# A change to a kernel

A Trainium2 kernel in raw Bass. Each change is traced through the code before it is run; then its result is given, and at the end why.

## The inputs

The reference program's inputs, by name, type and shape:

~~~text
x: float32 [3327, 256]
adj: float32 [3327, 3327]
L0_gnn_W_sa: float32 [256, 256]
L0_gnn_a_sa: float32 [1, 512]
L0_gnn_W_gcnb: float32 [256, 256]
L0_gnn_b_gcnb: float32 [256]
L0_gnn_Wa: float32 [1, 512]
L0_gnn_ba: float32 [1]
L0_gnn_Wb: float32 [1, 512]
L0_gnn_bb: float32 [1]
L1_gnn_W: float32 [256, 256]
L1_gnn_b: float32 [256]
L2_gnn_W1: float32 [128, 256]
L2_gnn_b1: float32 [128]
L2_gnn_W2: float32 [256, 128]
L2_gnn_b2: float32 [256]
L3_gnn_W: float32 [256, 256]
L3_gnn_b: float32 [256]
~~~

## The kernel

This version passes the check below. Parts that the changes do not touch are left out, as marked.

~~~python
from contextlib import ExitStack
import concourse.bass as bass
from concourse import mybir
ALU = mybir.AluOpType
ACT = mybir.ActivationFunctionType
F32 = mybir.dt.float32
F16 = mybir.dt.float16
F8 = mybir.dt.float8e4
U8 = mybir.dt.uint8
P = 128
N = 3327
NT = -(-N // P)
PAIRS = NT // 2
D = 256
KC = D // P
HALF = NT // 2
EPS_LN = 1e-5
EPS_ATT = 1e-5
SLOPE = 0.01
SY = 256.0
SAB = 32.0
SM = SAB * SAB
TINY = 1e-30
TRANSPOSE0_AT, PROJECT0_AT = 2, 6
TRANSPOSE_AT, PROJECT_AT = 19, 24
GA = D
ONE = D + 2
WT = D + 3
WTP = D + 4
WM = D + 1
WMP = D + 2
SMALL = 6
WG = D + SMALL
def resnorm_gnn_kernel(nc, adjT, x_rows, x_cols, W_sa, a_sa, W_gcnb, b_gcnb, gate_cols, gate_bias,
                       W1g, b1g, W2a, b2a, W2bT, b2b, W3T, b3, out):
    scratch8 = nc.dram_tensor("adj8", [NT * P * NT * P], U8, kind="Internal").ap()
    a_rows = nc.dram_tensor("a_rows", [NT, P], F32, kind="Internal").ap()
    with ExitStack() as ctx:
        def sb(name, shape, dt):
            return ctx.enter_context(nc.sbuf_tensor(name, shape, dt))
        def ps(name, shape):
            return ctx.enter_context(nc.psum_tensor(name, shape, F32))
        def sem(name):
            return ctx.enter_context(nc.semaphore(name))
        ya = sb("ya", [P, NT, 2, WTP], F16)
        yb = sb("yb", [P, NT, 2, D], F16)
        ym = sb("ym", [P, NT, 2, WMP], F16)
        xres = sb("xres", [P, NT, D], F32)
# ... lines 49 to 51 left out
        adj8 = sb("adj8_sb", [P, 2, NT * P], F8)
        prod = sb("prod", [P, 2, HALF * P], F32)
        mhi = sb("mhi", [P, 2, NT * P], F16)
        mlo = sb("mlo", [P, 2, NT * P], F16)
        a_bc = sb("a_bc", [P, 2, P], F32)
        wh = sb("wh", [P, KC, D], F32)
        wg = sb("wg", [P, KC, WG], F32)
        w1 = sb("w1", [P, KC, D], F32)
        wc = sb("wc", [P, KC, D], F32)
        w3 = sb("w3", [P, KC, D], F32)
        w2a_sb = sb("w2a_sb", [P, D], F32)
        w2b_sb = sb("w2b_sb", [P, D], F32)
        b1col = sb("b1col", [P, 1], F32)
        b1rep = sb("b1rep", [P, P], F32)
        asa_bc = sb("asa_bc", [P, 2, D], F32)
        bg_bc = sb("bg_bc", [P, D], F32)
        b1_bc = sb("b1_bc", [P, D], F32)
        bc_bc = sb("bc_bc", [P, D], F32)
        b3_bc = sb("b3_bc", [P, D], F32)
        gate_bc = sb("gate_bc", [P, 2], F32)
        ident = sb("ident", [P, P], F32)
        ident16 = sb("ident16", [P, P], F16)
        minus_half = sb("minus_half", [P, 3], F32)
        xT = sb("xT", [P, 2, KC, P], F32)
        xn = sb("xn", [P, 2, D], F32)
        small = sb("small", [P, 2, SMALL], F32)
        ds = sb("ds", [P, 2, 1], F32)
        own = sb("own", [P, 2, 6], F32)
        den = sb("den", [P, 3], F32)
# ... lines 81 to 83 left out
        yscale = sb("yscale", [P, 2, 1], F32)
# ... lines 85 to 89 left out
        hb = asa_bc[:, 0, :]
# ... lines 91 to 93 left out
        pow_out = sb("pow_out", [P, 2, 3], F32)
        sum_ps = [ps(f"sum_ps{u}", [P, 512]) for u in range(2)]
        att_ps = [ps(f"att_ps{u}", [P, 512]) for u in range(2)]
        tr_ps = ps("tr_ps", [P, KC, P])
        pj_ps = ps("pj_ps", [P, 512])
        idle_ps = ps("idle_ps", [P, 512])
        weights_in = sem("weights_in")
        late_in = sem("late_in")
        x_in = sem("x_in")
# ... lines 103 to 106 left out
        comb_done = sem("comb_done")
        comb_saved = sem("comb_saved")
        xT_in = [sem(f"xT_in{u}") for u in range(2)]
        first_proj = sem("first_proj")
        small_ready = sem("small_ready")
        exps_ready = sem("exps_ready")
        ab_ready = sem("ab_ready")
        ds_ready = sem("ds_ready")
        first_hi = sem("first_hi")
        first_lo = sem("first_lo")
        a_out = sem("a_out")
        vec = sem("vec")
        adj32_in = [sem(f"adj32_in{u}") for u in range(2)]
# ... lines 120 to 123 left out
        mlo_ready = sem("mlo_ready")
# ... lines 125 to 127 left out
        agg_done = sem("agg_done")
# ... lines 129 to 139 left out
        xT_ready = sem("xT_ready")
        projected = sem("projected")
        hb_ready = sem("hb_ready")
# ... lines 143 to 146 left out
        result_out = [sem(f"result_out{u}") for u in range(2)]
        def wait(eng, s, value):
            if not (isinstance(value, int) and value <= 0):
                eng.wait_ge(s, value)
        def count(l, t):
            return l * NT + t + 1
        start_reg = {}
        def tile_of(eng, t):
            start = t * (P * NT * P)
            if not isinstance(t, int):
                if eng not in start_reg:
                    start_reg[eng] = eng.alloc_register("tile_start")
                eng.reg_mov(start_reg[eng], start)
                start = eng.snap(start_reg[eng])
            return scratch8[bass.ds(start, P * NT * P)].rearrange("(p f) -> p f", p=P)
        y_of = [ya, yb, ya, yb]
        w_of = [None, w1, wc, w3]
        block = ctx.enter_context(nc.Block())
        @block.sync
        def _(sp):
            sp.dma_start(wh[:], W_sa).then_inc(weights_in, 16)
            sp.dma_start(wg[:, :, 0:D], W_gcnb).then_inc(weights_in, 16)
            sp.dma_start(wg[:, :, D:D + 4], gate_cols).then_inc(weights_in, 16)
            sp.dma_start(asa_bc[:], a_sa.partition_broadcast(P)).then_inc(weights_in, 16)
            sp.dma_start(gate_bc[:], gate_bias.partition_broadcast(P)).then_inc(weights_in, 16)
            def load_adj32(t, u, p):
                wait(sp, cast_done, t - 1)
                wait(sp, mask_done, 2 * (t - 1))
                sp.dma_start(adj32[:, u, :], adjT[t]).then_inc(adj32_in[u], 16)
            def load_xT(t, u):
                wait(sp, first_proj, t - 1)
                sp.dma_start(xT[:, u], x_cols[t]).then_inc(xT_in[u], 16)
            def store_a(t):
                sp.wait_ge(ab_ready, t + 1)
                sp.dma_start(a_rows[t].rearrange("(p a) -> p a", a=1), abcols[:, t, 0:1]).then_inc(a_out, 16)
            load_xT(0, 0)
            load_xT(1, 1)
            sp.dma_start(w2a_sb[:], W2a).then_inc(late_in, 16)
            sp.dma_start(w2b_sb[:], W2bT).then_inc(late_in, 16)
            sp.dma_start(b1col[:], b2a).then_inc(late_in, 16)
            sp.dma_start(bc_bc[:], b2b.partition_broadcast(P)).then_inc(late_in, 16)
            sp.dma_start(w1[:], W1g).then_inc(late_in, 16)
            sp.dma_start(w3[:], W3T).then_inc(late_in, 16)
            sp.dma_start(bg_bc[:], b_gcnb.partition_broadcast(P)).then_inc(late_in, 16)
            sp.dma_start(b1_bc[:], b1g.partition_broadcast(P)).then_inc(late_in, 16)
            sp.dma_start(b3_bc[:], b3.partition_broadcast(P)).then_inc(late_in, 16)
            load_adj32(0, 0, 0)
            load_adj32(1, 1, 0)
            sp.dma_start(xres[:], x_rows).then_inc(x_in, 16)
            with sp.Fori(1, PAIRS) as p:
                for u in range(2):
                    store_a(2 * p + u - 2)
                    load_xT(2 * p + u, u)
            for t in range(NT - 2, NT):
                store_a(t)
            def load_a(t, u):
                wait(sp, prod_ready, 2 * (t - 1))
                sp.dma_start(a_bc[:, u, :], a_rows[t].partition_broadcast(P)).then_inc(a_in[u], 16)
            sp.wait_ge(a_out, 16 * NT)
            load_a(0, 0)
            load_a(1, 1)
            def layer0(t, u, p, ahead=True):
                dst = tile_of(sp, t)
                sp.wait_ge(cast_done, t + 1)
                sp.dma_start(dst, adj8[:, u, :].bitcast(U8)).then_inc(adj8_out[u], 16)
                if ahead:
                    load_a(t + 2, u)
                    load_adj32(t + 2, u, p + 1)
# ... lines 215 to 219 left out
            for u in range(2):
                sp.wait_ge(adj8_out[u], 16 * PAIRS)
            for l in range(1, 4):
                with sp.Fori(0, PAIRS) as p:
                    for u in range(2):
                        t = 2 * p + u
                        src = tile_of(sp, t)
                        sp.wait_ge(agg_done, count(l, t - 2))
                        sp.dma_start(adj8[:, u, :].bitcast(U8), src).then_inc(adj8_in[u], 16)
        @block.scalar
        def _(act):
            def first(t, u):
                act.wait_ge(small_ready, t + 1)
                nc.scalar.activation(abcols[:, t, :], small[:, u, 4:6], ACT.Exp,
                                     scale=-(1.0 - SLOPE))
                nc.scalar.activation(cols[:, t, 0:2], small[:, u, 4:6], ACT.Exp,
                                     scale=-SLOPE).then_inc(exps_ready, 1)
                nc.scalar.activation(ya[:, t, 0, 0:ONE], sum_ps[u][:, 0:ONE], ACT.Copy,
                                     scale=SY)
                act.wait_ge(ds_ready, t + 1)
                nc.scalar.activation(ym[:, t, 0, 0:D], att_ps[u][:, 0:D], ACT.Copy,
                                     scale=ds[:, u, :]).then_inc(first_hi, 1)
            with act.Fori(0, PAIRS) as p:
                for u in range(2):
                    first(2 * p + u, u)
            def wait_for_cast(t, u, p):
                act.wait_ge(adj32_in[u], 16 * (p + 1))
                wait(act, agg_done, t - 1)
                wait(act, adj8_out[u], 16 * p)
            def cast(t, u):
                nc.scalar.copy(adj8[:, u, :], adj32[:, u, :], saturate=False).then_inc(cast_done, 1)
            def high_part(t, u, h):
                act.wait_ge(mask_done, 2 * t + h + 1)
                if h == 0:
                    wait(act, agg_done, t - 1)
                nc.scalar.copy(mhi[:, u, h * HALF * P:(h + 1) * HALF * P],
                               prod[:, h, :]).then_inc(mhi_ready, 1)
            def epilogue0(t, v):
                act.wait_ge(gate_in, t + 1)
                nc.scalar.activation(gates[:, v, :], gates[:, v, :], ACT.Sigmoid).then_inc(gate_out, 1)
                act.wait_ge(coef_ready, t + 1)
                nc.scalar.activation(t3[:], att_ps[v][:, 0:D], ACT.Copy,
                                     scale=coef[:, v, :]).then_inc(att_scaled, 1)
                act.wait_ge(z_ready, t + 1)
                nc.scalar.activation(sg[:], z[:], ACT.Sigmoid).then_inc(sig_ready, 1)
            def next_rows(l, t, v):
                act.wait_ge(transposed, count(l, t))
                nc.scalar.copy(xT[:, v], tr_ps[:]).then_inc(xT_ready, 1)
                act.wait_ge(projected, count(l, t))
                dst = y_of[l + 1][:, t, 0, 0:D]
                if l < 2:
                    act.wait_ge(yscale_ready, count(l, t))
                if l == 0:
                    nc.scalar.activation(dst, pj_ps[:, 0:D], ACT.Copy,
                                         scale=yscale[:, v, :]).then_inc(hi_ready, 1)
                elif l == 1:
                    act.wait_ge(hb_ready, t + 1)
                    nc.scalar.activation(dst, hb, ACT.Copy, scale=yscale[:, v, :]).then_inc(hi_ready, 1)
                else:
                    act.wait_ge(hb_ready, NT + t + 1)
                    nc.scalar.activation(dst, hb, ACT.Copy, scale=SY).then_inc(hi_ready, 1)
            def window0(t, u, p, ahead=True):
                v = 1 - u
                has_prev = not (isinstance(t, int) and t == 0)
                if ahead:
                    wait_for_cast(t + 1, v, p + u)
                if has_prev:
                    epilogue0(t - 1, v)
                if ahead:
                    cast(t + 1, v)
                    high_part(t + 1, v, 0)
                if has_prev:
                    next_rows(0, t - 1, v)
                if ahead:
                    high_part(t + 1, v, 1)
            wait_for_cast(0, 0, 0)
            cast(0, 0)
            high_part(0, 0, 0)
            high_part(0, 0, 1)
# ... lines 299 to 312 left out
        def _(pool):
# ... lines 314 to 322 left out
            def product(t, u, h, p):
                if h == 0:
                    pool.wait_ge(a_in[u], 16 * (p + 1))
                wait(pool, mlo_ready, 2 * (t - 1) + h + 1)
                wait(pool, mhi_ready, 2 * (t - 1) + h + 1)
                b = abcols[:, h * HALF:(h + 1) * HALF, 1:2].broadcast_to([P, HALF, P])
                a = a_bc[:, u:u + 1, :].broadcast_to([P, HALF, P])
                nc.gpsimd.tensor_tensor(prod[:, h, :].rearrange("p (j i) -> p j i", i=P), a, b,
                                        ALU.mult).then_inc(prod_ready, 1)
            def power(l, t, v):
                n = 3 if l == 0 else 1
                pool.wait_ge(var_ready, count(l, t))
                nc.gpsimd.tensor_tensor(pow_out[:, v, 0:n], pow_in[:, v, 0:n], minus_half[:, 0:n],
                                        ALU.pow).then_inc(pow_ready, 1)
            def save_x(l, t, v):
                pool.wait_ge(x_ready, count(l, t))
                nc.gpsimd.tensor_copy(xres[:, t, :], xn[:, v, :]).then_inc(x_saved, 1)
            def window0(t, u, p, ahead=2):
                v = 1 - u
                if not (isinstance(t, int) and t == 0):
                    power(0, t - 1, v)
                if ahead >= 1:
                    product(t + 1, v, 1, p + u)
                if not (isinstance(t, int) and t == 0):
                    save_x(0, t - 1, v)
                if ahead >= 2:
                    product(t + 2, u, 0, p + 1)
# ... lines 350 to 362 left out
            for l in range(1, 4):
                with pool.Fori(0, PAIRS) as p:
                    for v in range(2):
# ... lines 366 to 369 left out
                        else:
                            pool.wait_ge(x_ready, count(l, t))
                            pool.dma_start(out[t], xn[:, v, :]).then_inc(result_out[v], 16)
            for v in range(2):
                pool.wait_ge(result_out[v], 16 * PAIRS)
        @block.vector
        def _(dve):
            done = [0]
            def link(ins):
                done[0] = done[0] + 1
                ins.then_inc(vec, 1)
            def linked():
                dve.wait_ge(vec, done[0])
            dve.wait_ge(weights_in, 16 * 5)
            for c in range(KC):
                for side in range(2):
                    nc.vector.tensor_tensor_reduce(
                        out=(t1, t3, z, sg)[2 * c + side][:], in0=wh[:, c, :], in1=asa_bc[:, side, :], scale=1.0, scalar=0.0,
                        op0=ALU.mult, op1=ALU.add,
                        accum_out=wg[:, c, D + 4 + side:D + 5 + side]).then_inc(proj_cols_made, 1)
            def first(t, u):
                dve.wait_ge(first_proj, t + 1)
                nc.vector.tensor_copy(small[:, u, :], sum_ps[u][:, D:WG]).then_inc(small_ready, 1)
                dve.wait_ge(exps_ready, t + 1)
                nc.vector.tensor_scalar(ds[:, u, :], cols[:, t, 1:2], SY, None, ALU.mult).then_inc(ds_ready, 1)
                nc.vector.tensor_scalar(abcols[:, t, :], abcols[:, t, :], SAB, None, ALU.mult).then_inc(ab_ready, 1)
                nc.vector.tensor_tensor(cols[:, t, 2:4], small[:, u, 2:4], gate_bc[:], ALU.add)
                dve.wait_ge(ds_ready, t + 1)
                link(nc.vector.tensor_copy(ym[:, t, 0, D:WM], ds[:, u, :]))
                dve.wait_ge(first_hi, t + 1)
                nc.vector.scalar_tensor_tensor(ya[:, t, 1, 0:ONE], sum_ps[u][:, 0:ONE], SY, ya[:, t, 0, 0:ONE],
                                               ALU.mult, ALU.subtract)
                linked()
                nc.vector.tensor_tensor(ym[:, t, 1, D:WM], ds[:, u, :], ym[:, t, 0, D:WM], ALU.subtract)
                nc.vector.scalar_tensor_tensor(ym[:, t, 1, 0:D], att_ps[u][:, 0:D], ds[:, u, :], ym[:, t, 0, 0:D],
                                               ALU.mult, ALU.subtract).then_inc(first_lo, 1)
            with dve.Fori(0, PAIRS) as p:
                for u in range(2):
                    done[0] = 2 * p + u
                    first(2 * p + u, u)
            done[0] = NT
            dve.wait_ge(late_in, 16 * 9)
            link(nc.vector.memset(b1rep[:], 1.0))
            linked()
            nc.vector.tensor_scalar(b1rep[:], b1rep[:], b1col[:], None, ALU.mult).then_inc(comb_ready, 1)
            dve.wait_ge(comb_done, 1)
            nc.vector.tensor_copy(wc[:, 0, :], sum_ps[0][:, 0:D]).then_inc(comb_saved, 1)
            nc.vector.tensor_copy(wc[:, 1, :], sum_ps[1][:, 0:D]).then_inc(comb_saved, 1)
            nc.vector.tensor_tensor(bc_bc[:], att_ps[0][:, 0:D], bc_bc[:], ALU.add).then_inc(comb_saved, 1)
            base0 = NT + 1
            def attention(t, u, h, p):
                dve.wait_ge(prod_ready, 2 * t + h + 1)
                if h == 0:
                    dve.wait_ge(adj32_in[u], 16 * (p + 1))
                part = slice(h * HALF * P, (h + 1) * HALF * P)
                nc.vector.scalar_tensor_tensor(prod[:, h, :], prod[:, h, :], SM, adj32[:, u, part],
                                               ALU.min, ALU.mult).then_inc(mask_done, 1)
                dve.wait_ge(mhi_ready, 2 * t + h + 1)
                nc.vector.tensor_tensor(mlo[:, u, part], prod[:, h, :], mhi[:, u, part],
                                        ALU.subtract).then_inc(mlo_ready, 1)
            def layernorm(l, t, v):
                link(nc.vector.bn_stats(stats[:, 0:6], xs[:, v, :]))
                linked()
                nc.vector.tensor_copy(stats[:, 6:7], stats[:, 0:1])
                link(nc.vector.bn_aggr(mean_var[:, v, :], stats[:, 0:6]))
                linked()
                nc.vector.tensor_scalar(pow_in[:, v, 0:1], mean_var[:, v, 1:2], EPS_LN, None,
                                        ALU.add).then_inc(var_ready, 1)
                dve.wait_ge(pow_ready, count(l, t))
                if l in (1, 2):
                    wait(dve, transposed, count(l, t - 2))
                    wait(dve, x_saved, count(l, t - 2))
                nc.vector.tensor_scalar(xn[:, v, :], xs[:, v, :], mean_var[:, v, 0:1], pow_out[:, v, 0:1],
                                        ALU.subtract, ALU.mult).then_inc(x_ready, 1)
            LINKS0 = 8
            def epilogue0(t, v):
                done[0] = base0 + LINKS0 * t
                T, M = sum_ps[v], att_ps[v]
                link(nc.vector.tensor_copy(own[:, v, 0:4], cols[:, t, 0:4]))
                dve.wait_ge(agg_done, t + 1)
                linked()
                nc.vector.scalar_tensor_tensor(gates[:, v, :], T[:, GA:GA + 2], 1.0 / SY, own[:, v, 2:4],
                                               ALU.mult, ALU.add).then_inc(gate_in, 1)
                link(nc.vector.tensor_scalar(den[:, 0:1], M[:, D:WM], own[:, v, 0:1], EPS_ATT * SM * SY,
                                             ALU.mult, ALU.add))
                linked()
                link(nc.vector.reciprocal(den[:, 1:2], den[:, 0:1]))
                link(nc.vector.scalar_tensor_tensor(t1[:], T[:, 0:D], 1.0 / SY, bg_bc[:], ALU.mult, ALU.add))
                dve.wait_ge(gate_out, t + 1)
                linked()
                nc.vector.scalar_tensor_tensor(coef[:, v, :], den[:, 1:2], own[:, v, 0:1], gates[:, v, 0:1],
                                               ALU.mult, ALU.mult).then_inc(coef_ready, 1)
                nc.vector.tensor_scalar(pow_in[:, v, 1:2], T[:, ONE:WT], TINY, None, ALU.max)
                nc.vector.tensor_scalar(pow_in[:, v, 2:3], T[:, ONE:WT], 1.0, TINY, ALU.add, ALU.max)
                link(nc.vector.tensor_scalar(den[:, 2:3], T[:, ONE:WT], 0.0, None, ALU.is_gt))
                dve.wait_ge(att_scaled, t + 1)
                nc.vector.scalar_tensor_tensor(z[:], t1[:], gates[:, v, 1:2], t3[:],
                                               ALU.mult, ALU.add).then_inc(z_ready, 1)
                dve.wait_ge(sig_ready, t + 1)
                if isinstance(t, int) and t == 0:
                    dve.wait_ge(x_in, 16)
                link(nc.vector.tensor_tensor(xs[:, v, :], sg[:], xres[:, t, :], ALU.add))
                linked()
                layernorm(0, t, v)
                nc.vector.tensor_tensor(cols[:, t, 4:5], pow_out[:, v, 1:2], den[:, 2:3], ALU.mult)
                nc.vector.tensor_copy(cols[:, t, 5:6], pow_out[:, v, 2:3])
                nc.vector.scalar_tensor_tensor(yscale[:, v, :], pow_out[:, v, 1:2], SY, den[:, 2:3],
                                               ALU.mult, ALU.mult).then_inc(yscale_ready, 1)
            def rows(l, t, v):
                y = y_of[l + 1]
                dve.wait_ge(projected, count(l, t))
                if l < 2:
                    dve.wait_ge(yscale_ready, count(l, t))
                if l == 0:
                    dve.wait_ge(hi_ready, count(l, t))
                    nc.vector.scalar_tensor_tensor(y[:, t, 1, 0:D], pj_ps[:, 0:D], yscale[:, v, :],
                                                   y[:, t, 0, 0:D], ALU.mult, ALU.subtract).then_inc(lo_ready, 1)
                else:
                    nc.vector.tensor_tensor(hb, pj_ps[:, 0:D], (bc_bc if l == 1 else b3_bc)[:],
                                            ALU.add).then_inc(hb_ready, 1)
                    dve.wait_ge(hi_ready, count(l, t))
                    nc.vector.scalar_tensor_tensor(y[:, t, 1, 0:D], hb, yscale[:, v, :] if l == 1 else SY,
                                                   y[:, t, 0, 0:D], ALU.mult, ALU.subtract).then_inc(lo_ready, 1)
            LINKS, LINKS3 = 5, 3
            def epilogue(l, t, v):
                done[0] = base0 + LINKS0 * NT + LINKS * (NT * (l - 1) + t)
                A = sum_ps[v]
                link(nc.vector.tensor_copy(own[:, v, 4:6], cols[:, t, 4:6]))
                linked()
                if l == 1:
                    link(nc.vector.tensor_scalar(escale[:, v, :], own[:, v, 4:5], 1.0 / SY, None, ALU.mult))
                    nc.vector.tensor_scalar(yscale[:, v, :], own[:, v, 5:6], SY, None,
                                            ALU.mult).then_inc(yscale_ready, 1)
                else:
                    link(nc.vector.tensor_scalar(escale[:, v, :], own[:, v, 5:6], 1.0 / SY, None, ALU.mult))
                linked()
                dve.wait_ge(agg_done, count(l, t))
                wait(dve, x_saved, count(l - 1, t))
                if l == 1:
                    nc.vector.scalar_tensor_tensor(t1[:], A[:, 0:D], escale[:, v, :], b1_bc[:],
                                                   ALU.mult, ALU.add).then_inc(sum_read, 1)
                    dve.wait_ge(sum_read, t + 1)
                    link(nc.vector.scalar_tensor_tensor(xs[:, v, :], t1[:], 0.0, xres[:, t, :], ALU.max, ALU.add))
                else:
                    link(nc.vector.scalar_tensor_tensor(xs[:, v, :], A[:, 0:D], escale[:, v, :],
                                                        xres[:, t, :], ALU.mult, ALU.add))
                linked()
                layernorm(l, t, v)
            def epilogue3(t, v, p):
                done[0] = base0 + LINKS0 * NT + LINKS * NT * 2 + LINKS3 * t
                dve.wait_ge(agg_done, count(3, t))
                dve.wait_ge(x_ready, count(3, t - 2))
                dve.wait_ge(x_saved, count(2, t))
                link(nc.vector.scalar_tensor_tensor(xs[:, v, :], sum_ps[v][:, 0:D], 1.0 / SY, xres[:, t, :],
                                                    ALU.mult, ALU.add))
                linked()
                wait(dve, result_out[v], 16 * p)
                if isinstance(t, int):
                    dve.wait_ge(transposed, count(2, NT - 1))
                    dve.wait_ge(x_saved, count(2, NT - 1))
                layernorm(3, t, v)
            def window0(t, u, p, ahead=True):
                v = 1 - u
                has_prev = not (isinstance(t, int) and t == 0)
                if has_prev:
                    epilogue0(t - 1, v)
                if ahead:
                    attention(t + 1, v, 0, p + u)
                if has_prev:
                    rows(0, t - 1, v)
                if ahead:
                    attention(t + 1, v, 1, p + u)
            attention(0, 0, 0, 0)
# ... lines 543 to 548 left out
            for u in range(2):
                window0(NT - 2 + u, u, PAIRS - 1, ahead=(u == 0))
            epilogue0(NT - 1, 1)
            rows(0, NT - 1, 1)
            def turn(l, p, first=False):
                for v in range(2):
                    t = 2 * p + v
                    if l < 3:
                        epilogue(l, t, v)
                    else:
                        epilogue3(t, v, p)
                    if l < 3 and not (first and v == 0):
                        rows(l, t - 1, 1 - v)
            for l in range(1, 4):
                turn(l, 0, True)
                with dve.Fori(1, PAIRS) as p:
                    turn(l, p)
                if l < 3:
                    rows(l, NT - 1, 1)
        @block.tensor
        def _(pe):
            pe.wait_ge(weights_in, 16 * 5)
            pe.wait_ge(proj_cols_made, 2 * KC)
            def first(t, u, p):
                pe.wait_ge(xT_in[u], 16 * (p + 1))
                wait(pe, first_lo, t - 1)
                for c in range(KC):
                    nc.tensor.matmul(sum_ps[u][:, 0:WG], xT[:, u, c, :], wg[:, c, :],
                                     start=(c == 0), stop=(c == KC - 1))
                for c in range(KC):
                    last = nc.tensor.matmul(att_ps[u][:, 0:D], xT[:, u, c, :], wh[:, c, :],
                                            start=(c == 0), stop=(c == KC - 1))
                last.then_inc(first_proj, 1)
            for u in range(2):
                first(u, u, 0)
            with pe.Fori(1, PAIRS) as p:
                for u in range(2):
                    first(2 * p + u, u, p)
            pe.wait_ge(comb_ready, 1)
            pe.wait_ge(late_in, 16 * 9)
            pe.wait_ge(first_lo, NT)
            for c in range(KC):
                nc.tensor.matmul(sum_ps[c][:, 0:D], w2a_sb[:, c * P:(c + 1) * P], w2b_sb[:], start=True, stop=True)
            nc.tensor.matmul(att_ps[0][:, 0:D], b1rep[:], w2b_sb[:], start=True, stop=True).then_inc(comb_done, 1)
            pe.wait_ge(comb_saved, 3)
            pe.wait_ge(ident_made, 4)
            def transpose(l, t, v):
                pe.wait_ge(x_ready, count(l, t))
                wait(pe, xT_ready, count(l, t) - 1)
                for c in range(KC):
                    last = nc.tensor.transpose(tr_ps[:, c, :], xn[:, v, c * P:(c + 1) * P], ident[:])
                last.then_inc(transposed, 1)
            def project(l, t, v):
                pe.wait_ge(xT_ready, count(l, t))
                wait(pe, lo_ready, count(l, t) - 1)
                for c in range(KC):
                    last = nc.tensor.matmul(pj_ps[:, 0:D], xT[:, v, c, :], w_of[l + 1][:, c, :],
                                            start=(c == 0), stop=(c == KC - 1))
                last.then_inc(projected, 1)
            def window0(t, u):
                v = 1 - u
                has_prev = not (isinstance(t, int) and t == 0)
                wait(pe, x_ready, t - 1)
                pe.wait_ge(cast_done, t + 1)
                for j in range(NT):
                    if j % HALF == 0:
                        pe.wait_ge(mlo_ready, 2 * t + j // HALF + 1)
                    hi, lo = mhi[:, u, j * P:(j + 1) * P], mlo[:, u, j * P:(j + 1) * P]
                    nc.tensor.matmul(att_ps[u][:, 0:WM], hi, ym[:, j, 0, 0:WM], start=(j == 0), stop=False)
                    nc.tensor.matmul(att_ps[u][:, 0:WM], hi, ym[:, j, 1, 0:WM], start=False, stop=False)
                    nc.tensor.matmul(att_ps[u][:, 0:WM], lo, ym[:, j, 0, 0:WM], start=False, stop=(j == NT - 1))
                for j in range(NT):
                    if has_prev and j == TRANSPOSE0_AT:
                        transpose(0, t - 1, v)
                    if has_prev and j == PROJECT0_AT:
                        project(0, t - 1, v)
                    w = adj8[:, u, j * P:(j + 1) * P]
                    nc.tensor.matmul(sum_ps[u][:, 0:WT], w, ya[:, j, 0, 0:WT], start=(j == 0), stop=False)
                    last = nc.tensor.matmul(sum_ps[u][:, 0:ONE], w, ya[:, j, 1, 0:ONE], start=False,
                                            stop=(j == NT - 1))
                last.then_inc(agg_done, 1)
            for u in range(2):
                window0(u, u)
            with pe.Fori(1, PAIRS) as p:
                for u in range(2):
                    window0(2 * p + u, u)
            def window(l, t, u, p):
                v = 1 - u
                y = y_of[l]
                starts = isinstance(t, int) and t == 0
                pe.wait_ge(x_ready, count(l, t - 2))
                pe.wait_ge(adj8_in[u], 16 * (PAIRS * (l - 1) + p + 1))
                if l == 2:
                    if starts:
                        pe.wait_ge(lo_ready, count(1, 0))
                    nc.tensor.matmul(sum_ps[u][:, 0:D], ident16[:], y[:, t, 0, 0:D], start=True, stop=False)
                    nc.tensor.matmul(sum_ps[u][:, 0:D], ident16[:], y[:, t, 1, 0:D], start=False, stop=False)
# ... lines 646 to 670 left out
def kernel(**inputs):
# ... lines 672 to 701 left out
    aps = [nc.dram_tensor(k, a.shape, mybir.dt.from_np(a.dtype), kind="ExternalInput").ap()
           for k, a in arrays.items()]
    out = nc.dram_tensor("out", (NT, P, D), F32, kind="ExternalOutput").ap()
# ... lines 705 to 708 left out
~~~

## The check

Each version is built for the chip and then run in the instruction-level simulator with its race detector on. The run must end, and the outputs must be finite and agree with the reference within bounds. A version can fail by a data race, a semaphore race, a deadlock, NaN or inf, wrong values, a read of memory that it has not written, or a refusal by the build. The simulator fills memory that was never written with NaN and refuses most reads of bytes that still belong to an earlier tile.

## Change 1, to the kernel above

~~~diff
--- before.py
+++ after.py
@@ -18,6 +18,8 @@
 EPS_ATT = 1e-5
 SLOPE = 0.01
 SY = 256.0
+SX = 256.0
+SW = 256.0
 SAB = 32.0
 SM = SAB * SAB
 TINY = 1e-30
@@ -56,11 +58,12 @@
         a_bc = sb("a_bc", [P, 2, P], F32)
         wh = sb("wh", [P, KC, D], F32)
         wg = sb("wg", [P, KC, WG], F32)
-        w1 = sb("w1", [P, KC, D], F32)
-        wc = sb("wc", [P, KC, D], F32)
-        w3 = sb("w3", [P, KC, D], F32)
-        w2a_sb = sb("w2a_sb", [P, D], F32)
-        w2b_sb = sb("w2b_sb", [P, D], F32)
+        w16 = sb("w16", [P, 3, KC, 2, D], F16)
+        staged = mlo[:, 1, :].bitcast(F32)
+        w1 = staged[:, 0:KC * D].rearrange("p (c n) -> p c n", c=KC)
+        w3 = staged[:, KC * D:2 * KC * D].rearrange("p (c n) -> p c n", c=KC)
+        w2a_sb = staged[:, 2 * KC * D:2 * KC * D + D]
+        w2b_sb = staged[:, 2 * KC * D + D:2 * KC * D + 2 * D]
         b1col = sb("b1col", [P, 1], F32)
         b1rep = sb("b1rep", [P, P], F32)
         asa_bc = sb("asa_bc", [P, 2, D], F32)
@@ -73,6 +76,8 @@
         ident16 = sb("ident16", [P, P], F16)
         minus_half = sb("minus_half", [P, 3], F32)
         xT = sb("xT", [P, 2, KC, P], F32)
+        xTh = sb("xTh", [P, 2, KC, P], F16)
+        xTl = sb("xTl", [P, 2, KC, P], F16)
         xn = sb("xn", [P, 2, D], F32)
         small = sb("small", [P, 2, SMALL], F32)
         ds = sb("ds", [P, 2, 1], F32)
@@ -107,13 +112,19 @@
         comb_done = sem("comb_done")
         comb_saved = sem("comb_saved")
         xT_in = [sem(f"xT_in{u}") for u in range(2)]
-        first_proj = sem("first_proj")
+        sums_projected = sem("sums_projected")
+        h_projected = sem("h_projected")
         small_ready = sem("small_ready")
         exps_ready = sem("exps_ready")
         ab_ready = sem("ab_ready")
         ds_ready = sem("ds_ready")
-        first_hi = sem("first_hi")
-        first_lo = sem("first_lo")
+        sums_hi = sem("sums_hi")
+        sums_lo = sem("sums_lo")
+        h_hi = sem("h_hi")
+        h_lo = sem("h_lo")
+        w16_hi = sem("w16_hi")
+        w16_ready = sem("w16_ready")
+        xT_hi = sem("xT_hi")
         a_out = sem("a_out")
         vec = sem("vec")
         adj32_in = [sem(f"adj32_in{u}") for u in range(2)]
@@ -160,7 +171,6 @@
                 start = eng.snap(start_reg[eng])
             return scratch8[bass.ds(start, P * NT * P)].rearrange("(p f) -> p f", p=P)
         y_of = [ya, yb, ya, yb]
-        w_of = [None, w1, wc, w3]
         block = ctx.enter_context(nc.Block())
         @block.sync
         def _(sp):
@@ -174,37 +184,44 @@
                 wait(sp, mask_done, 2 * (t - 1))
                 sp.dma_start(adj32[:, u, :], adjT[t]).then_inc(adj32_in[u], 16)
             def load_xT(t, u):
-                wait(sp, first_proj, t - 1)
+                wait(sp, h_projected, t - 1)
                 sp.dma_start(xT[:, u], x_cols[t]).then_inc(xT_in[u], 16)
             def store_a(t):
                 sp.wait_ge(ab_ready, t + 1)
                 sp.dma_start(a_rows[t].rearrange("(p a) -> p a", a=1), abcols[:, t, 0:1]).then_inc(a_out, 16)
             load_xT(0, 0)
             load_xT(1, 1)
-            sp.dma_start(w2a_sb[:], W2a).then_inc(late_in, 16)
-            sp.dma_start(w2b_sb[:], W2bT).then_inc(late_in, 16)
+            sp.dma_start(w2a_sb, W2a).then_inc(late_in, 16)
+            sp.dma_start(w2b_sb, W2bT).then_inc(late_in, 16)
             sp.dma_start(b1col[:], b2a).then_inc(late_in, 16)
             sp.dma_start(bc_bc[:], b2b.partition_broadcast(P)).then_inc(late_in, 16)
-            sp.dma_start(w1[:], W1g).then_inc(late_in, 16)
-            sp.dma_start(w3[:], W3T).then_inc(late_in, 16)
+            sp.dma_start(w1, W1g).then_inc(late_in, 16)
+            sp.dma_start(w3, W3T).then_inc(late_in, 16)
             sp.dma_start(bg_bc[:], b_gcnb.partition_broadcast(P)).then_inc(late_in, 16)
             sp.dma_start(b1_bc[:], b1g.partition_broadcast(P)).then_inc(late_in, 16)
             sp.dma_start(b3_bc[:], b3.partition_broadcast(P)).then_inc(late_in, 16)
-            load_adj32(0, 0, 0)
-            load_adj32(1, 1, 0)
-            sp.dma_start(xres[:], x_rows).then_inc(x_in, 16)
-            with sp.Fori(1, PAIRS) as p:
-                for u in range(2):
-                    store_a(2 * p + u - 2)
-                    load_xT(2 * p + u, u)
-            for t in range(NT - 2, NT):
-                store_a(t)
             def load_a(t, u):
                 wait(sp, prod_ready, 2 * (t - 1))
                 sp.dma_start(a_bc[:, u, :], a_rows[t].partition_broadcast(P)).then_inc(a_in[u], 16)
-            sp.wait_ge(a_out, 16 * NT)
+            def first(p):
+                for u in range(2):
+                    store_a(2 * p + u - 2)
+                    load_xT(2 * p + u, u)
+            first(1)
+            sp.wait_ge(a_out, 16 * 2)
             load_a(0, 0)
             load_a(1, 1)
+            first(2)
+            load_adj32(0, 0, 0)
+            with sp.Fori(3, PAIRS // 2 + 1) as p:
+                first(p)
+            load_adj32(1, 1, 0)
+            sp.dma_start(xres[:], x_rows).then_inc(x_in, 16)
+            with sp.Fori(PAIRS // 2 + 1, PAIRS) as p:
+                first(p)
+            for t in range(NT - 2, NT):
+                store_a(t)
+            sp.wait_ge(a_out, 16 * NT)
             def layer0(t, u, p, ahead=True):
                 dst = tile_of(sp, t)
                 sp.wait_ge(cast_done, t + 1)
@@ -235,10 +252,14 @@
                 nc.scalar.activation(cols[:, t, 0:2], small[:, u, 4:6], ACT.Exp,
                                      scale=-SLOPE).then_inc(exps_ready, 1)
                 nc.scalar.activation(ya[:, t, 0, 0:ONE], sum_ps[u][:, 0:ONE], ACT.Copy,
-                                     scale=SY)
+                                     scale=SY).then_inc(sums_hi, 1)
                 act.wait_ge(ds_ready, t + 1)
+                act.wait_ge(h_projected, t + 1)
                 nc.scalar.activation(ym[:, t, 0, 0:D], att_ps[u][:, 0:D], ACT.Copy,
-                                     scale=ds[:, u, :]).then_inc(first_hi, 1)
+                                     scale=ds[:, u, :]).then_inc(h_hi, 1)
+            act.wait_ge(late_in, 16 * 9)
+            for w, n in ((w1, 0), (w3, 2)):
+                nc.scalar.activation(w16[:, n, :, 0, :], w, ACT.Copy, scale=SW).then_inc(w16_hi, 1)
             with act.Fori(0, PAIRS) as p:
                 for u in range(2):
                     first(2 * p + u, u)
@@ -264,7 +285,7 @@
                 nc.scalar.activation(sg[:], z[:], ACT.Sigmoid).then_inc(sig_ready, 1)
             def next_rows(l, t, v):
                 act.wait_ge(transposed, count(l, t))
-                nc.scalar.copy(xT[:, v], tr_ps[:]).then_inc(xT_ready, 1)
+                nc.scalar.activation(xTh[:, v], tr_ps[:], ACT.Copy, scale=SX).then_inc(xT_hi, 1)
                 act.wait_ge(projected, count(l, t))
                 dst = y_of[l + 1][:, t, 0, 0:D]
                 if l < 2:
@@ -292,6 +313,10 @@
                     next_rows(0, t - 1, v)
                 if ahead:
                     high_part(t + 1, v, 1)
+            act.wait_ge(comb_done, 1)
+            for c in range(KC):
+                nc.scalar.activation(w16[:, 1, c, 0, :], sum_ps[c][:, 0:D], ACT.Copy,
+                                     scale=SW).then_inc(w16_hi, 1)
             wait_for_cast(0, 0, 0)
             cast(0, 0)
             high_part(0, 0, 0)
@@ -387,35 +412,49 @@
                         out=(t1, t3, z, sg)[2 * c + side][:], in0=wh[:, c, :], in1=asa_bc[:, side, :], scale=1.0, scalar=0.0,
                         op0=ALU.mult, op1=ALU.add,
                         accum_out=wg[:, c, D + 4 + side:D + 5 + side]).then_inc(proj_cols_made, 1)
+            def h_low(t, u):
+                dve.wait_ge(h_hi, t + 1)
+                nc.vector.scalar_tensor_tensor(ym[:, t, 1, 0:D], att_ps[u][:, 0:D], ds[:, u, :], ym[:, t, 0, 0:D],
+                                               ALU.mult, ALU.subtract).then_inc(h_lo, 1)
             def first(t, u):
-                dve.wait_ge(first_proj, t + 1)
+                done[0] = t
+                dve.wait_ge(sums_projected, t + 1)
                 nc.vector.tensor_copy(small[:, u, :], sum_ps[u][:, D:WG]).then_inc(small_ready, 1)
+                if not (isinstance(t, int) and t == 0):
+                    h_low(t - 1, 1 - u)
                 dve.wait_ge(exps_ready, t + 1)
                 nc.vector.tensor_scalar(ds[:, u, :], cols[:, t, 1:2], SY, None, ALU.mult).then_inc(ds_ready, 1)
                 nc.vector.tensor_scalar(abcols[:, t, :], abcols[:, t, :], SAB, None, ALU.mult).then_inc(ab_ready, 1)
                 nc.vector.tensor_tensor(cols[:, t, 2:4], small[:, u, 2:4], gate_bc[:], ALU.add)
                 dve.wait_ge(ds_ready, t + 1)
                 link(nc.vector.tensor_copy(ym[:, t, 0, D:WM], ds[:, u, :]))
-                dve.wait_ge(first_hi, t + 1)
+                dve.wait_ge(sums_hi, t + 1)
                 nc.vector.scalar_tensor_tensor(ya[:, t, 1, 0:ONE], sum_ps[u][:, 0:ONE], SY, ya[:, t, 0, 0:ONE],
-                                               ALU.mult, ALU.subtract)
+                                               ALU.mult, ALU.subtract).then_inc(sums_lo, 1)
                 linked()
                 nc.vector.tensor_tensor(ym[:, t, 1, D:WM], ds[:, u, :], ym[:, t, 0, D:WM], ALU.subtract)
-                nc.vector.scalar_tensor_tensor(ym[:, t, 1, 0:D], att_ps[u][:, 0:D], ds[:, u, :], ym[:, t, 0, 0:D],
-                                               ALU.mult, ALU.subtract).then_inc(first_lo, 1)
-            with dve.Fori(0, PAIRS) as p:
-                for u in range(2):
-                    done[0] = 2 * p + u
+            for u in range(2):
+                first(u, u)
+            with dve.Fori(1, PAIRS) as p:
+                for u in range(2):
                     first(2 * p + u, u)
+            h_low(NT - 1, 1)
             done[0] = NT
             dve.wait_ge(late_in, 16 * 9)
             link(nc.vector.memset(b1rep[:], 1.0))
             linked()
             nc.vector.tensor_scalar(b1rep[:], b1rep[:], b1col[:], None, ALU.mult).then_inc(comb_ready, 1)
+            for i, (w, n) in enumerate(((w1, 0), (w3, 2))):
+                dve.wait_ge(w16_hi, i + 1)
+                for c in range(KC):
+                    nc.vector.scalar_tensor_tensor(w16[:, n, c, 1, :], w[:, c, :], SW, w16[:, n, c, 0, :],
+                                                   ALU.mult, ALU.subtract).then_inc(w16_ready, 1)
             dve.wait_ge(comb_done, 1)
-            nc.vector.tensor_copy(wc[:, 0, :], sum_ps[0][:, 0:D]).then_inc(comb_saved, 1)
-            nc.vector.tensor_copy(wc[:, 1, :], sum_ps[1][:, 0:D]).then_inc(comb_saved, 1)
             nc.vector.tensor_tensor(bc_bc[:], att_ps[0][:, 0:D], bc_bc[:], ALU.add).then_inc(comb_saved, 1)
+            for c in range(KC):
+                dve.wait_ge(w16_hi, 3 + c)
+                nc.vector.scalar_tensor_tensor(w16[:, 1, c, 1, :], sum_ps[c][:, 0:D], SW, w16[:, 1, c, 0, :],
+                                               ALU.mult, ALU.subtract).then_inc(w16_ready, 1)
             base0 = NT + 1
             def attention(t, u, h, p):
                 dve.wait_ge(prod_ready, 2 * t + h + 1)
@@ -473,9 +512,14 @@
                 layernorm(0, t, v)
                 nc.vector.tensor_tensor(cols[:, t, 4:5], pow_out[:, v, 1:2], den[:, 2:3], ALU.mult)
                 nc.vector.tensor_copy(cols[:, t, 5:6], pow_out[:, v, 2:3])
-                nc.vector.scalar_tensor_tensor(yscale[:, v, :], pow_out[:, v, 1:2], SY, den[:, 2:3],
+                nc.vector.scalar_tensor_tensor(yscale[:, v, :], pow_out[:, v, 1:2], SY / (SX * SW), den[:, 2:3],
                                                ALU.mult, ALU.mult).then_inc(yscale_ready, 1)
+            def xT_low(l, t, v):
+                dve.wait_ge(xT_hi, count(l, t))
+                nc.vector.scalar_tensor_tensor(xTl[:, v], tr_ps[:], SX, xTh[:, v],
+                                               ALU.mult, ALU.subtract).then_inc(xT_ready, 1)
             def rows(l, t, v):
+                xT_low(l, t, v)
                 y = y_of[l + 1]
                 dve.wait_ge(projected, count(l, t))
                 if l < 2:
@@ -485,8 +529,8 @@
                     nc.vector.scalar_tensor_tensor(y[:, t, 1, 0:D], pj_ps[:, 0:D], yscale[:, v, :],
                                                    y[:, t, 0, 0:D], ALU.mult, ALU.subtract).then_inc(lo_ready, 1)
                 else:
-                    nc.vector.tensor_tensor(hb, pj_ps[:, 0:D], (bc_bc if l == 1 else b3_bc)[:],
-                                            ALU.add).then_inc(hb_ready, 1)
+                    nc.vector.scalar_tensor_tensor(hb, pj_ps[:, 0:D], 1.0 / (SX * SW), (bc_bc if l == 1 else b3_bc)[:],
+                                                   ALU.mult, ALU.add).then_inc(hb_ready, 1)
                     dve.wait_ge(hi_ready, count(l, t))
                     nc.vector.scalar_tensor_tensor(y[:, t, 1, 0:D], hb, yscale[:, v, :] if l == 1 else SY,
                                                    y[:, t, 0, 0:D], ALU.mult, ALU.subtract).then_inc(lo_ready, 1)
@@ -571,14 +615,16 @@
             pe.wait_ge(proj_cols_made, 2 * KC)
             def first(t, u, p):
                 pe.wait_ge(xT_in[u], 16 * (p + 1))
-                wait(pe, first_lo, t - 1)
+                wait(pe, sums_lo, t - 1)
                 for c in range(KC):
-                    nc.tensor.matmul(sum_ps[u][:, 0:WG], xT[:, u, c, :], wg[:, c, :],
-                                     start=(c == 0), stop=(c == KC - 1))
+                    last = nc.tensor.matmul(sum_ps[u][:, 0:WG], xT[:, u, c, :], wg[:, c, :],
+                                            start=(c == 0), stop=(c == KC - 1))
+                last.then_inc(sums_projected, 1)
+                wait(pe, h_lo, t - 1)
                 for c in range(KC):
                     last = nc.tensor.matmul(att_ps[u][:, 0:D], xT[:, u, c, :], wh[:, c, :],
                                             start=(c == 0), stop=(c == KC - 1))
-                last.then_inc(first_proj, 1)
+                last.then_inc(h_projected, 1)
             for u in range(2):
                 first(u, u, 0)
             with pe.Fori(1, PAIRS) as p:
@@ -586,11 +632,13 @@
                     first(2 * p + u, u, p)
             pe.wait_ge(comb_ready, 1)
             pe.wait_ge(late_in, 16 * 9)
-            pe.wait_ge(first_lo, NT)
+            pe.wait_ge(sums_lo, NT)
+            pe.wait_ge(h_lo, NT)
             for c in range(KC):
-                nc.tensor.matmul(sum_ps[c][:, 0:D], w2a_sb[:, c * P:(c + 1) * P], w2b_sb[:], start=True, stop=True)
-            nc.tensor.matmul(att_ps[0][:, 0:D], b1rep[:], w2b_sb[:], start=True, stop=True).then_inc(comb_done, 1)
-            pe.wait_ge(comb_saved, 3)
+                nc.tensor.matmul(sum_ps[c][:, 0:D], w2a_sb[:, c * P:(c + 1) * P], w2b_sb, start=True, stop=True)
+            nc.tensor.matmul(att_ps[0][:, 0:D], b1rep[:], w2b_sb, start=True, stop=True).then_inc(comb_done, 1)
+            pe.wait_ge(comb_saved, 1)
+            pe.wait_ge(w16_ready, 3 * KC)
             pe.wait_ge(ident_made, 4)
             def transpose(l, t, v):
                 pe.wait_ge(x_ready, count(l, t))
@@ -601,32 +649,45 @@
             def project(l, t, v):
                 pe.wait_ge(xT_ready, count(l, t))
                 wait(pe, lo_ready, count(l, t) - 1)
-                for c in range(KC):
-                    last = nc.tensor.matmul(pj_ps[:, 0:D], xT[:, v, c, :], w_of[l + 1][:, c, :],
-                                            start=(c == 0), stop=(c == KC - 1))
+                terms = [(x, c, part) for c in range(KC) for x, part in ((xTh, 0), (xTh, 1), (xTl, 0))]
+                for n, (x, c, part) in enumerate(terms):
+                    last = nc.tensor.matmul(pj_ps[:, 0:D], x[:, v, c, :], w16[:, l, c, part, :],
+                                            start=(n == 0), stop=(n == len(terms) - 1))
                 last.then_inc(projected, 1)
             def window0(t, u):
                 v = 1 - u
                 has_prev = not (isinstance(t, int) and t == 0)
                 wait(pe, x_ready, t - 1)
                 pe.wait_ge(cast_done, t + 1)
-                for j in range(NT):
-                    if j % HALF == 0:
-                        pe.wait_ge(mlo_ready, 2 * t + j // HALF + 1)
-                    hi, lo = mhi[:, u, j * P:(j + 1) * P], mlo[:, u, j * P:(j + 1) * P]
-                    nc.tensor.matmul(att_ps[u][:, 0:WM], hi, ym[:, j, 0, 0:WM], start=(j == 0), stop=False)
-                    nc.tensor.matmul(att_ps[u][:, 0:WM], hi, ym[:, j, 1, 0:WM], start=False, stop=False)
-                    nc.tensor.matmul(att_ps[u][:, 0:WM], lo, ym[:, j, 0, 0:WM], start=False, stop=(j == NT - 1))
-                for j in range(NT):
-                    if has_prev and j == TRANSPOSE0_AT:
-                        transpose(0, t - 1, v)
-                    if has_prev and j == PROJECT0_AT:
-                        project(0, t - 1, v)
-                    w = adj8[:, u, j * P:(j + 1) * P]
-                    nc.tensor.matmul(sum_ps[u][:, 0:WT], w, ya[:, j, 0, 0:WT], start=(j == 0), stop=False)
-                    last = nc.tensor.matmul(sum_ps[u][:, 0:ONE], w, ya[:, j, 1, 0:ONE], start=False,
-                                            stop=(j == NT - 1))
-                last.then_inc(agg_done, 1)
+                def attention(last_part):
+                    for j in range(NT):
+                        if j % HALF == 0:
+                            pe.wait_ge(mlo_ready, 2 * t + j // HALF + 1)
+                        hi, lo = mhi[:, u, j * P:(j + 1) * P], mlo[:, u, j * P:(j + 1) * P]
+                        nc.tensor.matmul(att_ps[u][:, 0:WM], hi, ym[:, j, 0, 0:WM], start=(j == 0), stop=False)
+                        nc.tensor.matmul(att_ps[u][:, 0:WM], hi, ym[:, j, 1, 0:WM], start=False, stop=False)
+                        last = nc.tensor.matmul(att_ps[u][:, 0:WM], lo, ym[:, j, 0, 0:WM],
+                                                start=False, stop=(j == NT - 1))
+                    if last_part:
+                        last.then_inc(agg_done, 1)
+                def neighbours(last_part):
+                    for j in range(NT):
+                        if has_prev and j == TRANSPOSE0_AT:
+                            transpose(0, t - 1, v)
+                        if has_prev and j == PROJECT0_AT:
+                            project(0, t - 1, v)
+                        w = adj8[:, u, j * P:(j + 1) * P]
+                        nc.tensor.matmul(sum_ps[u][:, 0:WT], w, ya[:, j, 0, 0:WT], start=(j == 0), stop=False)
+                        last = nc.tensor.matmul(sum_ps[u][:, 0:ONE], w, ya[:, j, 1, 0:ONE], start=False,
+                                                stop=(j == NT - 1))
+                    if last_part:
+                        last.then_inc(agg_done, 1)
+                if has_prev:
+                    attention(False)
+                    neighbours(True)
+                else:
+                    neighbours(False)
+                    attention(True)
             for u in range(2):
                 window0(u, u)
             with pe.Fori(1, PAIRS) as p:
~~~

### Trace

1. Hunks in order.
- SX, SW constants are added.
- w1, w3, w2a_sb, w2b_sb become views of `mlo[:, 1, :]`; wc is dropped, w16 added.
- xTh, xTl are added.
- first_proj, first_hi and first_lo are split into sums_* and h_*; w16_hi, w16_ready and xT_hi are new.
- w_of goes.
- SP: load_a(0), load_a(1), load_adj32 and x_rows are interleaved with first(p).
- ACT: sums_hi, h_hi, casts into w16; `next_rows` writes xTh and increments xT_hi.
- DVE: h_low, low parts of w16, yscale rescaled, `xT_low` inside `rows`, hb rescaled.
- PE: two projection semaphores, three-term fp16 project, window0 split into attention and neighbours.

2. Staging size. NT = 26, so mlo[:, 1, :] holds 3328 fp16 = 6656 bytes = 1664 fp32. The views use 0:512, 512:1024, 1024:1280 and 1280:1536. They fit. The first mlo[:, 1] overwrite is DVE attention(1). Before it, DVE waits w16_hi >= 2 (ACT reads of w1, w3) and comb_done >= 1 (PE reads of w2a, w2b).

3. w16 counts. ACT increments w16_hi twice, then twice more after comb_done. DVE waits 1, 2, 3, 4. w16_ready gets 2 + 2 + 2 = 6 = 3 * KC. For the combined weight, DVE reads sum_ps[0] after w16_hi 3 while ACT reads sum_ps[1]: separate banks. att_ps[0] is read by DVE alone. Nothing collides.

4. First stage, tiles 0, 1, 12, 25. PE first(t) waits sums_lo t-1 for sum_ps[u], then h_lo t-1 for att_ps[u]; both release tile t-2. DVE first(t) needs h_hi t in h_low(t-1); ACT gets there from h_projected t, which needs h_lo t-2, given in first(t-1). At t = 12 that is h_lo 10. Tile 25 is closed by `h_low(NT - 1, 1)`. ds[u] is rewritten at t after h_low(t-2) waited h_hi t-1. vec is t before first(t), and `linked()` waits t+1. This holds.

5. SP ranges: p = 1, 2, then 3..6, then 7..12. Only two stores are outstanding at `sp.wait_ge(a_out, 16 * 2)`, so 32 is exact. Question: does Pool still see abcols? `product` h = 0 reads abcols for tiles 0..12, and its printed wait is a_in >= 16. That formerly implied a_out 16 * 26; now it implies only tiles 0 and 1. A Pool wait on ab_ready may stand in the left-out Pool lines; this stays open as a possible race.

6. Scaling. pj is SX*SW times the projection. Layer 0 yscale has `SY / (SX * SW)`; later layers use hb with 1/(SX*SW). fp16 holds about 65504, and a normalised row is at most about 16 * 256 = 4096. w16 is indexed by l: 0 is w1, 1 the combined weight, 2 is w3. Values agree.

7. window0. For t = 0 neighbours run first and attention increments agg_done; otherwise attention runs first and neighbours increment. One increment per tile. Who now supplies xT_ready? DVE `xT_low` in `rows(0, t - 1, v)`. During PE window0(t), DVE does epilogue0(t-1), attention(t+1, h0), rows(0, t-1). attention(t+1, h0) needs mhi_ready, whose ACT wait is agg_done t, already given by window t-1. So xT_ready t comes before agg_done t+1 is needed; layer 0 advances. tr_ps is read by ACT, then by DVE after xT_hi, and the next transpose waits xT_ready.

8. Layers 1 to 3. Old xT_ready was incremented by ACT right after `transposed`, independent of DVE. New xT_ready is incremented only by `xT_low`, called only at the head of `rows`. DVE `turn`, unchanged, does `epilogue(l, t, v)` and then `rows(l, t - 1, 1 - v)`. The epilogue contains `dve.wait_ge(agg_done, count(l, t))`.

9. PE side. The body of `window` is partly left out. The printed facts are `v = 1 - u`, the buffer of tile t-1, the wait `x_ready, count(l, t - 2)` at the start, and TRANSPOSE_AT, PROJECT_AT = 19, 24, both under NT = 26. These place transpose(l, t-1, v) and project(l, t-1, v) inside window(l, t)'s loop, before its last matmul and its agg_done.

10. Run l = 1. t = 0: nothing of layer 1 to project; agg_done reaches 27, and DVE epilogue(1, 0) makes x_ready 27; rows is skipped (first and v == 0). t = 1: PE reaches j = 19, transposes tile 0, transposed becomes 27. ACT writes xTh, xT_hi = 27, then waits projected 27. At j = 24 PE project(1, 0) waits xT_ready >= 27; 26 came from layer 0. DVE is in epilogue(1, 1), waiting agg_done >= 28. That increment follows PE's j = 24..25. The 27th xT_ready needs rows(1, 0), behind epilogue(1, 1) on DVE's in-order stream. PE waits on DVE and DVE on PE.

11. Could another call free it? No printed line calls xT_low outside rows, and rows(1, 0) has only that place. Moving the project beyond agg_done would need an unseen line at odds with PROJECT_AT = 24.

12. Ranking. The cycle at layer 1, tile 1 occurs on every schedule if project sits where the constants and `v` put it. The Pool read of abcols would come earlier in time, but it depends on whether a left-out wait covers it. The forecast is a hang, with a data race second.

Verdict before the run: it deadlocks (chance of passing: 7 in 100).

### Result

The version deadlocked.

~~~text
DeadlockException: Deadlock detected!
simulate(): machine quiescent with 6 timeline(s) still parked — deadlock:
  Core 0: PE waits for DVE, DVE waits for PE.
  The program has branches, so an instruction said to be still to come may never run.
  Core 0: PE is stuck at I-2832 (EventSemaphore, just before kernel.py:654): xT_ready (Sem151) is 26 and must be >= 27. DVE I-1557 (TensorScalarPtr, kernel.py:519) would add 1, but comes 9 instructions after I-1541, where DVE is stuck; 7 more instructions would add to it.
  Core 0: DVE is stuck at I-1541 (EventSemaphore, just before kernel.py:553): agg_done (Sem139) is 27 and must be >= 28. PE I-2842 (Matmult, kernel.py:724) would add 1, but comes 10 instructions after I-2832, where PE is stuck; 10 more instructions would add to it.
  Core 0: ACT is stuck at I-607 (EventSemaphore, just before kernel.py:298): projected (Sem152) is 26 and must be >= 27. PE I-2838 (Matmult, kernel.py:654) would add 1, but comes 6 instructions after I-2832, where PE is stuck; 7 more instructions would add to it.
  Core 0: SP is stuck at I-288 (DMACopy, kernel.py:245): agg_done (Sem139) is 27 and must be >= 28. PE I-2842 (Matmult, kernel.py:724) would add 1, but comes 10 instructions after I-2832, where PE is stuck; 10 more instructions would add to it.
  Core 0: PL is stuck at I-819 (TensorTensor, kernel.py:360): var_ready (Sem146) is 27 and must be >= 28. DVE I-1551 (TensorScalarPtr, kernel.py:475) would add 1, but comes 6 instructions after I-1541, where DVE is stuck; 10 more instructions would add to it.
~~~

## Trying a fix

Step 10 found this cycle: PE at xT_ready 26 of 27, DVE at agg_done 27 of 28. A repair must run `xT_low` for tile t-1 before `epilogue(l, t, v)` in layers 1 and 2, keeping `rows` behind it; layer 0 may stay, and the last tile needs its own call.

~~~diff
--- before.py
+++ after.py
@@ -520,5 +520,6 @@
                                                ALU.mult, ALU.subtract).then_inc(xT_ready, 1)
             def rows(l, t, v):
-                xT_low(l, t, v)
+                if l == 0:
+                    xT_low(l, t, v)
                 y = y_of[l + 1]
                 dve.wait_ge(projected, count(l, t))
@@ -599,4 +600,6 @@
                     t = 2 * p + v
                     if l < 3:
+                        if not (first and v == 0):
+                            xT_low(l, t - 1, 1 - v)
                         epilogue(l, t, v)
                     else:
@@ -609,4 +612,5 @@
                     turn(l, p)
                 if l < 3:
+                    xT_low(l, NT - 1, 1)
                     rows(l, NT - 1, 1)
         @block.tensor
~~~

`xT_low` for t-1 needs only `xT_hi`, which follows the transpose of t-1, whose `x_ready` came from the previous epilogue. PE can then project and reach agg_done. Each tile still gives one `xT_ready`, and no vec link moves. The left-out end of `window` likely treats the last tile as in layer 0. The open risk is the `abcols` race of step 5, or values not yet reached; the deadlock itself should go. Chance of passing: 80 in 100.

The patched version passed the check.

The run confirms that the check passes with all three edits together; no edit was tried alone, and the patched version was not run on a chip. The patch cures the fault. In layers 1 and 2 it gives up the chance for the opening copies of `epilogue` to run before `xT_hi` of the previous tile. The try's reading of the end of `window` is a guess at left-out lines, which the pass agrees with. The try is too strict in saying that a repair must run `xT_low` before `epilogue(l, t, v)`: a place inside `epilogue`, before `dve.wait_ge(agg_done, count(l, t))`, would also break this cycle.

## Why change 1 failed

The rule comes from the code and the message: each engine runs its own stream in order, so an increment placed behind a blocked wait cannot occur. Before the change, ACT's copy gave `xT_ready` right after `transposed`, so for tile t the wait on `agg_done` in `epilogue(l, t + 1, ...)` did not stand before it.

A chip would hang too (not run): the Trainium skill lists an unsatisfiable set of semaphore waits as a cause of kernel hangs.

The trace in hindsight. The forecast was right. Steps 8 to 10 decided it. Step 4 is false in one place: `h_projected` t needs "h_lo t-2, given in first(t-1)". The semaphore value t-2 comes from `h_low(t-3)`, called in `first(t-2)`; the conclusion stands. Step 8 goes too far in calling the old increment "independent of DVE": `transposed` follows `x_ready`, which DVE increments; what the old increment did not need was the next tile's `epilogue`.

Steps 9 and 11 rested partly on the left-out body of `window`. The message settles the order that they assumed: on PE, the projection matmul I-2838 and the `agg_done` matmul I-2842 both come after the stuck I-2832, in that order.

Step 5 named a possible Pool race on `abcols`. The patched version keeps those printed lines and passes the race detector, so a left-out line likely orders the read.

To carry over. When an increment moves to another engine, or later in its own stream, find where its new call stands in that engine's order, and check that no earlier wait there depends, directly or through other engines, on work that can run only after that increment. Test a later layer as well as the first, since here `window0` and `turn` order the calls differently.
